# A change to a kernel

A Trainium2 kernel in raw Bass. Each change is traced through the code before it is run; then its result is given, and at the end why.

## The inputs

From the reference program:

~~~python
kernel_name = 'mk_adj_preln_d4_adj_r2_be23f4'
~~~

The reference program's inputs, by name, type and shape:

~~~text
x: float32 [16, 512, 384]
adj: bool [16, 512, 512]
L0_gnn_W: float32 [12, 384, 32]
L0_gnn_b: float32 [32]
L0_gnn_w_src: float32 [12, 32, 1]
L0_gnn_w_dst: float32 [12, 32, 1]
L0_gnn_H_w: float32 [384, 384]
L0_gnn_H_b: float32 [384]
L1_gnn_Wq: float32 [384, 384]
L1_gnn_bq: float32 [384]
L1_gnn_Wk: float32 [384, 384]
L1_gnn_bk: float32 [384]
L1_gnn_Wv: float32 [384, 384]
L1_gnn_bv: float32 [384]
L1_gnn_Wf: float32 [384, 384]
L1_gnn_bf: float32 [384]
L2_gnn_W: float32 [12, 384, 32]
L2_gnn_b: float32 [32]
L2_gnn_w_src: float32 [12, 32, 1]
L2_gnn_w_dst: float32 [12, 32, 1]
L2_gnn_H_w: float32 [384, 384]
L2_gnn_H_b: float32 [384]
L3_gnn_W: float32 [12, 384, 32]
L3_gnn_b: float32 [32]
L3_gnn_w_src: float32 [12, 32, 1]
L3_gnn_w_dst: float32 [12, 32, 1]
L3_gnn_H_w: float32 [384, 384]
L3_gnn_H_b: float32 [384]
~~~

## The kernel

This version passes the check below. Parts that the changes do not touch are left out, as marked.

~~~python
from contextlib import ExitStack
import concourse.bass as bass
from concourse import mybir
F32 = mybir.dt.float32
F32R = mybir.dt.float32r
BF16 = mybir.dt.bfloat16
U8 = mybir.dt.uint8
ALU = mybir.AluOpType
ACT = mybir.ActivationFunctionType
AX_X = mybir.AxisListType.X
P = 128
B = 16
N = 512
D = 384
NT = N // P
KC = D // P
H = 12
E = D // H
PAIRS = H // 2
MH = 6
MD = D // MH
EPS = 1e-5
# ... lines 23 to 33 stand in the diff
MPAIRS = MH // 2
MTASKS = (("hT", 0), ("hT", 1), ("hT", 2), ("q", 0), ("v", 0), ("k", 0), ("v", 1), ("q", 1), ("v", 2),
          ("k", 1), ("v", 3), ("q", 2), ("k", 2))
MT = len(MTASKS)
SPLIT = tuple(n for n, (kind, c) in enumerate(MTASKS) if kind in "qk")
TASK_AT = {10: 0, 11: 1, 12: 2, 13: 3, 14: 4, 16: 5, 17: 6, 19: 7, 21: 8, 22: 9}
LATE_AT = {0: 10, 1: 11, 3: 12}
M_FIRST = 6
AT_STATS = 5
TURN = 3
AT_PV = 9 + TURN
OUT_AT = {6: 0, 7: 1, 8: 2, 10: 3}
CUT = 11
def program(nc, x, adj, adj_t, gat_w, gat_bias, gat_ws, wq, wk, wv, wf, mha_bias, mha_bf, out, passes=("g0", "m", "g2")):
    ctx = ExitStack()
    with ctx:
        def sb(name, shape, dt=F32):
            return ctx.enter_context(nc.sbuf_tensor(name, shape, dt))
        def sem(name):
            return ctx.enter_context(nc.semaphore(name))
        xin = sb("xin", [P, 2, NT, D])
        hn = sb("hn", [P, NT, D])
        hnT = sb("hnT", [P, KC, N])
        hn1 = sb("hn1", [P, NT, D])
        skip = sb("skip", [P, 2, NT, D])
        with nc.sbuf_tensor("gate", [P, 2, NT, D], F32) as gate:
            pass
        q_parts = sb("q_parts", [P, MH, N], F32R)
        with nc.sbuf_tensor("vals", [P, 2, NT, H, 64], F32) as vals:
            pass
# ... lines 64 to 69 stand in the diff
        accT = sb("accT", [P, 2, N])
        rcp = sb("rcp", [P, NT, 2])
        o1 = sb("o1", [P, 2, NT, D])
        ex = sb("ex", [P, NT, D])
        res = sb("res", [P, NT, D])
        rows = sb("rows", [P, N])
        vrow = sb("vrow", [P, N])
        vparts = sb("vparts", [P, 2, N], F32R)
        maskb = sb("maskb", [P, 2, NT, N], U8)
        wcat = sb("wcat", [P, KC, 2 * D])
# ... lines 80 to 89 stand in the diff
        st6 = sb("st6", [P, NT, 6])
        mv = sb("mv", [P, NT, 2])
        veps = sb("veps", [P, NT])
        mhalf = sb("mhalf", [P, NT])
        minus1 = sb("minus1", [P, 1])
        rstd = sb("rstd", [P, NT])
        nmr = sb("nmr", [P, NT])
        dm = sb("dm", [P, 2])
        slope = sb("slope", [P, 1])
        low = sb("low", [P, 1])
        mwf = sb("mwf", [P, KC, D])
        negm = sb("negm", [P, 2, NT, N])
        mbias = sb("mbias", [P, 3, KC])
# ... lines 103 to 105 left out
        mwq, mwk = wcat[:, :, 0:D], wcat[:, :, D:2 * D]
        mwv = hb[:, 0:KC, :]
        mv_tile = skip
        probT = wts
        ctxT = thT
# ... lines 111 to 114 left out
        banks = [ctx.enter_context(nc.psum_tensor(f"bank{i}", [P, 512], F32))[:, :] for i in range(8)]
        vbc, acc, back, ring = banks[0:4], banks[4], banks[5], banks[6:8]
        s_ps, pt_ps, ctx_ps, mring, out_ps = banks[0:2], banks[2:4], banks[4], banks[5:7], banks[7]
# ... lines 118 to 120 left out
        w_in = sem("w_in")
        const_step = sem("const_step")
        waits_met = {e.engine: sem(n + "_waits_met") for n, e in (("dve", nc.vector), ("pool", nc.gpsimd), ("sp", nc.sync), ("act", nc.scalar))}
# ... lines 124 to 127 left out
        bias_step = sem("bias_step")
        bias_done = sem("bias_done")
# ... lines 130 to 142 left out
        task_free = sem("task_free")
# ... lines 144 to 164 left out
        m_bf_in = sem("m_bf_in")
        m_scaled = sem("m_scaled")
        m_bias_done = sem("m_bias_done")
        m_bias_step = sem("m_bias_step")
# ... lines 169 to 196 left out
        def first_graphs_stored(eng, graphs, n):
            if not isinstance(graphs, int) or graphs > 0:
# ... lines 199 to 234 left out
                        slot(i, s, p, True, 2)
                    for p in range(3):
                        slot(i + 1, 1 - s, p, True, 2)
            for p in range(3, PAIRS):
                slot(base + B - 2, 0, p, True, 1)
            for p in range(PAIRS):
                slot(base + B - 1, 1, p, True, 0)
            drain(base + B - 1, 1)
        @block.sync
        def _(sp):
            sp.sem_inc(stored, 1)
# ... lines 246 to 252 stand in the diff
                    sp.wait_ge(skip_ready, i + 1)
                    met(sp)
                    sp.dma_start(xin[:, s], nodes(src[k + 2])).then_inc(x_in[s], 16)
                def next_mask(i, k, s):
                    sp.wait_ge(wts_ready, i * H + H)
                    met(sp)
                    load_mask(s, adj_t[k + 2])
                def store(i, k):
                    sp.wait_ge(res_ready, i + 2)
                    met(sp)
                    sp.dma_start(nodes(out[k]), res[:, :, :]).then_inc(stored, 16)
                next_x(base, 0, 0)
                with sp.Fori(0, B // 2 - 2) as j:
                    for s in range(2):
                        k = j * 2 + s
                        next_mask(base + k, k, s)
                        next_x(base + k + 1, k + 1, 1 - s)
                        store(base + k, k)
                for k in range(B - 4, B):
                    if k + 2 < B:
                        next_mask(base + k, k, k % 2)
                    if k + 3 < B:
# ... lines 275 to 281 stand in the diff
                sp.dma_start(res[:, :, :], nodes(src[0])).then_inc(m_x_in, 16)
                def turn(i, s, more):
                    if more:
                        sp.wait_ge(m_hn_ready, i + 1)
                        met(sp)
                        sp.dma_start(xin[:, s], nodes(src[i + 2])).then_inc(x_in[s], 16)
                        sp.wait_ge(m_negm_ready, i + 1)
                        met(sp)
                        load_mask(s, adj[i + 2])
                    sp.wait_ge(m_out_read, i * NT + NT + 1)
                    met(sp)
                    sp.dma_start(nodes(out[i]), res[:, :, :]).then_inc(stored, 16)
                def next_x(i):
                    sp.wait_ge(stored, (i + before) * 16 + 17)
                    met(sp)
                    sp.dma_start(res[:, :, :], nodes(src[i + 1])).then_inc(m_x_in, 16)
                with sp.Fori(0, B // 2 - 1) as j:
# ... lines 299 to 304 left out
            walk(sp, gat, mha)
            total = {"g0": B, "g2": 2 * B, "m": B}
            sp.wait_ge(stored, 16 * sum(total[q] for q in passes) + 1)
        @block.tensor
        def _(pe):
            pe.wait_ge(const_done, 1)
            pe.sem_inc(back_done, 1)
            pe.sem_inc(m_pv_done, 1)
            pe.sem_inc(m_out_done, 1)
            def task(i, s, k):
# ... lines 315 to 344 stand in the diff
                else:
                    pe.wait_ge(task_free, i * TASKS + T_D + 1)
                    for t in range(NT):
                        last = nc.tensor.transpose(bank[:, t * P:(t + 1) * P], rows[:, t * P:(t + 1) * P], ident[:, :])
                last.then_inc(task_done, 1)
            def broadcast_v(i, s, a):
                if a == 0:
                    pe.wait_ge(vlo_ready, i + 1)
                if not (isinstance(i, int) and i == 0 and a < 4):
                    pe.wait_ge(wts_ready, i * H + a - 3)
                nc.tensor.matmul(vbc[a % 4][:, :], sel[:, a, :], vparts[:, s, :], start=True, stop=True).then_inc(vbc_done, 1)
            def weighted_sums(i, s, p):
                pe.wait_ge(vals_ready, i + 1)
                pe.wait_ge(wts_ready, i * H + 2 * p + 2)
                if not (isinstance(i, int) and i == 0 and p < 1):
# ... lines 360 to 363 left out
                                                wts[:, p % 2, a, t, :], start=t == 0, stop=t == NT - 1,
                                                tile_position=(0, 64 * a))
                last.then_inc(acc_done, 1)
            def turn_back(i, p):
                pe.wait_ge(acc_free, i * PAIRS + p + 2)
                if not (isinstance(i, int) and i == 0 and p < 1):
                    pe.wait_ge(o1_ready, i * PAIRS + p + 1)
                for t in range(NT):
                    last = nc.tensor.transpose(back[:, t * P:(t + 1) * P], accT[:, p % 2, t * P:(t + 1) * P], ident[:, :])
                last.then_inc(back_done, 1)
# ... lines 374 to 380 stand in the diff
                            pe.wait_ge(wprep_pool, layer + 1)
                            pe.wait_ge(sel_ready, 1)
                        if k == T_Z[-1]:
                            broadcast_v(i, s, 0)
                            broadcast_v(i, s, 1)
                        task(i, s, k)
                def slot(i, s, p, prev, nxt):
                    if p >= 1:
                        weighted_sums(i, s, p - 1)
                    elif prev:
                        weighted_sums(i - 1, 1 - s, PAIRS - 1)
# ... lines 392 to 394 left out
                    for n, k in enumerate(SLOT_TASKS[p]):
                        if nxt:
                            task(i + 1, 1 - s, k)
                        if n == 0 and p == PAIRS - 1 and nxt:
# ... lines 399 to 402 left out
                        elif n == 0 and prev:
# ... lines 404 to 408 left out
            def mha(src, before):
                def mtask(i, s, n):
                    kind, c = MTASKS[n]
                    bank = mring[n % 2]
                    if not (isinstance(i, int) and i == 0 and n < 2):
# ... lines 414 to 416 left out
                        elif n - 2 in SPLIT:
                            pe.wait_ge(m_split, i * len(SPLIT) + SPLIT.index(n - 2) + 1)
                    if kind == "hT":
                        if c == 0:
                            pe.wait_ge(m_hn_ready, i + 1)
                        for t in range(NT):
                            last = nc.tensor.transpose(bank[:, t * P:(t + 1) * P], hn[:, t, c * P:(c + 1) * P], ident[:, :])
                    elif kind == "v":
                        for k in range(KC):
                            last = nc.tensor.matmul(bank[:, 0:D], hnT[:, k, c * P:(c + 1) * P], mwv[:, k, :],
                                                    start=k == 0, stop=k == KC - 1)
                    else:
                        w = mwq if kind == "q" else mwk
                        if n == SPLIT[0]:
                            pe.wait_ge(m_task_free, i * MT + KC)
                        for k in range(KC):
                            last = nc.tensor.matmul(bank[:, :], w[:, k, c * P:(c + 1) * P], hnT[:, k, :],
                                                    start=k == 0, stop=k == KC - 1)
                    last.then_inc(m_task_done, 1)
                def score(i, u):
# ... lines 437 to 440 left out
                    if not (isinstance(i, int) and i == 0 and u < 2):
# ... lines 442 to 446 left out
                def turn_probs(i, u):
                    pe.wait_ge(m_prob_ready, i * UNITS + u + 1)
                    if not (isinstance(i, int) and i == 0 and u < 2):
                        pe.wait_ge(m_probT_ready, i * UNITS + u - 1)
                    for k in range(NT):
                        last = nc.tensor.transpose(pt_ps[u % 2][:, k * P:(k + 1) * P], probs[:, u % 3, k * P:(k + 1) * P], ident[:, :])
                    last.then_inc(m_turned, 1)
                def context(i, s, q):
                    pe.wait_ge(m_probT_ready, i * UNITS + 8 * q + 8)
                    if q == 0:
                        pe.wait_ge(m_task_free, i * MT + MTASKS.index(("v", NT - 1)) + 1)
                    pe.wait_ge(m_ctx_ready, i * MPAIRS + q + 1)
                    for k in range(NT):
                        for a in range(2):
                            h = 2 * q + a
                            last = nc.tensor.matmul(ctx_ps[64 * a:64 * a + 64, :], mv_tile[:, s, k, h * MD:(h + 1) * MD],
                                                    probT[:, (s + q) % 2, a, k, :], start=k == 0, stop=k == NT - 1,
                                                    tile_position=(0, 64 * a))
                    last.then_inc(m_pv_done, 1)
                def project(i, t):
                    if t == 0:
# ... lines 468 to 474 stand in the diff
                    last.then_inc(m_out_done, 1)
                def pre(i, s):
                    for n in range(M_FIRST):
                        if n == SPLIT[0]:
                            pe.wait_ge(m_scaled, 1)
                        mtask(i, s, n)
                    score(i, 0)
                def at(i, s, u, prev, nxt):
                    if u < UNITS - 1:
                        score(i, u + 1)
                    elif nxt:
                        score(i + 1, 0)
                    if nxt and u in TASK_AT:
                        mtask(i + 1, 1 - s, TASK_AT[u])
                    if prev and u in LATE_AT:
                        mtask(i, s, LATE_AT[u])
                    if not prev and u + M_FIRST < MT:
                        mtask(i, s, M_FIRST + u)
                    if prev and u in OUT_AT:
# ... lines 494 to 496 left out
                    elif prev:
# ... lines 498 to 500 left out
                    elif prev and (u + UNITS - AT_PV) // 8 == 2 and (u + UNITS - AT_PV) % 8 == 0:
# ... lines 502 to 511 left out
        def _(act):
            act.sem_inc(acc_free, 1)
            act.sem_inc(m_ctx_ready, 1)
            def load_first_graph(src, graphs, gat_graphs):
                if not isinstance(gat_graphs, int) or gat_graphs > 0:
                    act.wait_ge(skip_ready, gat_graphs)
                first_graphs_stored(act, graphs, 2)
                met(act)
                act.dma_start(xin[:, 0], nodes(src[0])).then_inc(x_in[0], 16)
            def load_second_graph(src):
                act.dma_start(xin[:, 1], nodes(src[1])).then_inc(x_in[1], 16)
            def normalize(i, s):
                act.wait_ge(nmr_ready, i + 1)
                act.wait_ge(hn_used, i) if not (isinstance(i, int) and i == 0) else None
                for t in range(NT):
                    last = nc.scalar.activation(hn[:, t, :], xin[:, s, t, :], ACT.Relu, bias=nmr[:, t:t + 1], scale=rstd[:, t:t + 1])
                last.then_inc(hn_ready, 1)
# ... lines 529 to 546 stand in the diff
                                                scale=slope[0:ROWS, 0:1])
                elif k == T_S:
                    last = nc.scalar.activation(vrow[0:ROWS, :], bank[0:ROWS, :], ACT.Relu, bias=dm[0:ROWS, 0:1])
                else:
                    by_head = bank.rearrange("p (t c r) -> p t c r", t=NT, c=4)
                    for tile, r in ((ucol[:, s, :, :], 0), (dcol[:, :, :], HC), (vals[:, s, :, :, E], HC)):
                        last = nc.scalar.activation(tile.rearrange("p t (c r) -> p t c r", c=KC),
                                                    by_head[:, :, 0:KC, r:r + HC], ACT.Copy)
                last.then_inc(task_free, 1)
                if k == T_S:
                    act.wait_ge(task_free, i * TASKS + T_S + 1)
                    nc.scalar.activation(vrow[0:ROWS, :], vrow[0:ROWS, :], ACT.Exp, scale=-0.8).then_inc(rows_ready, 1)
                    act.wait_ge(rows_ready, i + 1)
                    nc.scalar.activation(vparts[0:ROWS, s, :], vrow[0:ROWS, :], ACT.Copy).then_inc(vhi_ready, 1)
            def copy_acc(i, p):
                act.wait_ge(acc_done, i * PAIRS + p + 1)
                if not (isinstance(i, int) and i == 0 and p < 2):
                    act.wait_ge(back_done, i * PAIRS + p)
                nc.scalar.activation(accT[:, p % 2, :], acc[:, :], ACT.Copy).then_inc(acc_free, 1)
            def exps(i, s):
                act.wait_ge(o1_ready, i * PAIRS + PAIRS + 1)
                if not (isinstance(i, int) and i == 0):
                    act.wait_ge(res_ready, i + 1)
                nc.scalar.activation(ex[:, :, :], o1[:, s, :, :], ACT.Exp, bias=minus1[:, :]).then_inc(exp_done, 1)
            def gat(base, layer, src, off):
# ... lines 572 to 578 stand in the diff
                        act.wait_ge(const_done, 1)
                        nc.scalar.activation(sel[:, :, :], selF, ACT.Copy).then_inc(sel_ready, 1)
                    normalize(i, s)
                    for k in range(TASKS):
                        if k == T_HT[0]:
                            act.wait_ge(bias_done, layer + 1)
                        if k == T_D:
                            normalize(i + 1, 1 - s)
                            act.wait_ge(vals_cleared, layer + 1)
                        empty(i, s, k)
                def slot(i, s, p, prev, nxt):
                    if p == 2 and prev:
# ... lines 591 to 593 left out
                    elif prev:
                        copy_acc(i - 1, PAIRS - 1)
                    if nxt:
                        for k in SLOT_TASKS[p]:
                            empty(i + 1, 1 - s, k)
                    if nxt == 2 and p == 5:
# ... lines 600 to 604 left out
            def mha(src, before):
# ... lines 606 to 612 left out
                def normalize(i, s, tiles=range(NT)):
                    act.wait_ge(m_nmr_ready, i + 1)
                    for t in tiles:
                        last = nc.scalar.activation(hn[:, t, :], xin[:, s, t, :], ACT.Relu, bias=nmr[:, t:t + 1], scale=rstd[:, t:t + 1])
                    if tiles[-1] == NT - 1:
                        last.then_inc(m_hn_ready, 1)
                def empty(i, s, n):
                    kind, c = MTASKS[n]
                    bank = mring[n % 2]
                    act.wait_ge(m_task_done, i * MT + n + 1)
                    if kind == "hT":
                        last = nc.scalar.activation(hnT[:, c, :], bank[:, :], ACT.Copy)
                    elif kind == "v":
                        last = nc.scalar.activation(mv_tile[:, s, c, :], bank[:, 0:D], ACT.Copy)
                    else:
                        for a in range(2):
                            own = slice(64 * a, 64 * a + 64)
                            if kind == "q":
                                last = nc.scalar.activation(q_parts[own, 2 * c + a, :], bank[own, :], ACT.Identity,
                                                            bias=mbias[own, 0, c:c + 1])
                            else:
                                for to in (slice(0, 64), slice(64, P)):
                                    last = nc.scalar.activation(k_parts[to, 0, 2 * c + a, :], bank[own, :], ACT.Identity,
                                                                bias=mbias[own, 1, c:c + 1])
                    last.then_inc(m_task_free, 1)
                def double_low(i, n):
                    c = MTASKS[n][1]
                    act.wait_ge(m_split, i * len(SPLIT) + SPLIT.index(n) + 1)
                    for a in range(2):
                        own, other = slice(64 * a, 64 * a + 64), slice(64 * (1 - a), 64 * (1 - a) + 64)
                        last = nc.scalar.activation(k_parts[other, 1, 2 * c + a, :],
                                                    k_parts[own, 1, 2 * c + a, :].bitcast(F32), ACT.Copy)
                    last.then_inc(m_k_doubled, 1)
                def exp(i, u):
                    act.wait_ge(m_masked, i * UNITS + u + 1)
                    if not (isinstance(i, int) and i == 0 and u < 3):
                        act.wait_ge(m_prob_ready, i * UNITS + u - 2)
                    r = u % 3
                    nc.scalar.activation(expd[:, r, :], scores[:, r, :], ACT.Exp, bias=nmax[:, r:r + 1], scale=-1.0,
                                         accum_out=rsum[:, r:r + 1]).then_inc(m_exp_done, 1)
                def copy_ctx(i, q):
# ... lines 654 to 656 left out
                    nc.scalar.activation(ctxT[:, q, :], ctx_ps[:, :], ACT.Identity, bias=mbias[:, 2, q:q + 1]).then_inc(m_ctx_ready, 1)
# ... lines 658 to 665 left out
                def at(i, s, u, prev, nxt):
                    exp(i, u)
                    for due, n in tuple(TASK_AT.items()) + tuple(LATE_AT.items()):
                        if MTASKS[n][0] != "k" or (due + 3) % UNITS != u:
                            continue
                        if n in TASK_AT.values() and due + 3 < UNITS:
                            if nxt:
                                double_low(i + 1, n)
                        elif prev:
                            double_low(i, n)
                    if not prev and u >= 3 and M_FIRST + u - 3 < MT and MTASKS[M_FIRST + u - 3][0] == "k":
                        double_low(i, M_FIRST + u - 3)
                    if nxt and u == AT_STATS + 2:
                        normalize(i + 1, 1 - s, range(2))
                    if nxt and u == AT_STATS + 3:
                        normalize(i + 1, 1 - s, range(2, NT))
                    if nxt and u in TASK_AT:
                        empty(i + 1, 1 - s, TASK_AT[u])
                    if prev and u in LATE_AT:
                        empty(i, s, LATE_AT[u])
                    if not prev and u + M_FIRST < MT:
# ... lines 687 to 689 left out
                    elif prev and u == AT_PV + 16 - UNITS:
# ... lines 691 to 694 left out
        def _(dve):
# ... lines 696 to 700 left out
            nc.vector.memset(brow[:, :], 0.0)
            nc.vector.memset(onesb[:, :], 0.0)
# ... lines 703 to 706 left out
            for q in (Q0, Q1, Q2):
                nc.vector.memset(slope[q:q + HC, :], 0.8)
                nc.vector.memset(low[q:q + 2 * HC, :], -1.0)
            for q in (Q0, Q1):
                nc.vector.memset(onesb[q:q + 1, :], 1.0)
            nc.vector.memset(onesb[Q2:Q2 + 1, :], 1.0).then_inc(const_step, 1)
            dve.wait_ge(const_step, 2)
            for q in (Q0, Q1, Q2):
                last = nc.vector.memset(low[q:q + HC, :], 0.0)
            last.then_inc(const_step, 1)
            def ln_stats(s, loads, n, stats_done, aggr_done, var_done):
                dve.wait_ge(x_in[s], loads)
                for t in range(NT):
                    last = nc.vector.bn_stats(st6[:, t, :], xin[:, s, t, :])
                last.then_inc(stats_done, 1)
                dve.wait_ge(stats_done, n)
                met(dve)
                for t in range(NT):
                    last = nc.vector.bn_aggr(mv[:, t, :], st6[:, t, :])
# ... lines 726 to 746 stand in the diff
                                               op0=ALU.mult, op1=ALU.mult).then_inc(nmr_ready, 1)
            def dmax(i, s):
                d_bank = ring[(s * TASKS + T_D) % 2]
                dve.wait_ge(task_done, i * TASKS + T_D + 1)
                nc.vector.tensor_reduce(dm[0:ROWS, 0:1], d_bank[0:ROWS, :], AX_X, ALU.max).then_inc(dmax_done, 1)
                dve.wait_ge(dmax_done, i + 1)
                nc.vector.scalar_tensor_tensor(out=dm[0:ROWS, 1:2], in0=dm[0:ROWS, 0:1], scalar=-1.0, in1=slope[0:ROWS, :],
                                               op0=ALU.mult, op1=ALU.mult).then_inc(dmax_ready, 1)
            def v_low(i, s):
                dve.wait_ge(vhi_ready, i + 1)
                nc.vector.scalar_tensor_tensor(out=vparts[0:ROWS, s, :], in0=vparts[0:ROWS, s, :].bitcast(F32),
# ... lines 758 to 764 stand in the diff
            def weights(i, s, a):
                dve.wait_ge(vbc_done, i * H + a + 1)
                if a == 0:
                    dve.wait_ge(task_free, i * TASKS + T_COL + 1)
                if a % 2 == 0 and not (isinstance(i, int) and i == 0 and a < 4):
                    dve.wait_ge(acc_done, i * PAIRS + a // 2 - 1)
                for t in range(NT):
                    last = nc.vector.scalar_tensor_tensor(out=wts[:, a // 2 % 2, a % 2, t, :], in0=vbc[a % 4][:, :],
                                                          scalar=ucol[:, s, t, a:a + 1], in1=maskb[:, s, t, :],
                                                          op0=ALU.max, op1=ALU.mult)
                last.then_inc(wts_ready, 1)
            def divide(i, s, p):
# ... lines 777 to 781 left out
                nc.vector.tensor_tensor(o1[:, s, :, 2 * p * E:(2 * p + 2) * E].rearrange("p t (a e) -> p t a e", e=E),
                                        b4[:, :, :, 0:E], rcp[:, :, :].unsqueeze(3).to_broadcast([P, NT, 2, E]),
                                        ALU.mult).then_inc(o1_ready, 1)
            def finish(i, s, off):
# ... lines 786 to 790 left out
                nc.vector.tensor_tensor(ex[:, :, :], ex[:, :, :], gate[:, s, :, :], ALU.mult).then_inc(gated, 1)
                dve.wait_ge(gated, i + 1)
                dve.wait_ge(stored, (i + off) * 16 + 1)
                nc.vector.tensor_tensor(res[:, :, :], ex[:, :, :], skip[:, s, :, :], ALU.add).then_inc(res_ready, 1)
            def gat(base, layer, src, off):
                def nth(i, s):
                    return 8 * (i + off - s) + 16
                def pre(i, s):
                    stats(i, s)
                    neg_mean(i)
                    bias_rows(layer)
                    stats(i + 1, 1 - s)
                    neg_mean(i + 1)
# ... lines 804 to 817 stand in the diff
                    elif prev:
                        divide(i - 1, 1 - s, PAIRS + p - 2)
                    if p == 3 and nxt == 2:
                        stats(i + 2, s)
                    if p == 4 and nxt == 2:
                        neg_mean(i + 2)
                    if p == 5 and nxt:
                        v_low(i + 1, 1 - s)
                    weights(i, s, 2 * p + 1)
                    if p == 4 and nxt:
                        dmax(i + 1, 1 - s)
                    if p == 2 and prev:
                        finish(i - 1, 1 - s, off)
                def drain(i, s):
                    divide(i, s, PAIRS - 2)
                    divide(i, s, PAIRS - 1)
                    finish(i, s, off)
# ... lines 835 to 855 stand in the diff
                    dve.wait_ge(m_rstd_ready, i + 1)
                    nc.vector.scalar_tensor_tensor(out=nmr[:, :], in0=mv[:, :, 0], scalar=-1.0, in1=rstd[:, :],
                                                   op0=ALU.mult, op1=ALU.mult).then_inc(m_nmr_ready, 1)
                def split(i, n):
                    kind, c = MTASKS[n]
                    bank = mring[n % 2]
                    dve.wait_ge(m_task_free, i * MT + n + 1)
                    for a in range(2):
                        own, other = slice(64 * a, 64 * a + 64), slice(64 * (1 - a), 64 * (1 - a) + 64)
                        if kind == "q":
                            last = nc.vector.scalar_tensor_tensor(out=q_parts[other, 2 * c + a, :], in0=bank[own, :],
                                                                  scalar=mbias[own, 0, c:c + 1],
                                                                  in1=q_parts[own, 2 * c + a, :].bitcast(F32),
                                                                  op0=ALU.add, op1=ALU.subtract)
                        else:
                            last = nc.vector.scalar_tensor_tensor(out=k_parts[own, 1, 2 * c + a, :], in0=bank[own, :],
                                                                  scalar=mbias[own, 1, c:c + 1],
                                                                  in1=k_parts[own, 0, 2 * c + a, :].bitcast(F32),
                                                                  op0=ALU.add, op1=ALU.subtract)
                    last.then_inc(m_split, 1)
                def masked(i, s, u):
# ... lines 877 to 879 left out
                    if not (isinstance(i, int) and i == 0 and u < 3):
# ... lines 881 to 883 left out
                    nc.vector.tensor_tensor_reduce(out=scores[:, r, :], in0=s_ps[u % 2][:, :], in1=negm[:, s, u % NT, :],
                                                   scale=-1.0, scalar=3e38, op0=ALU.add, op1=ALU.min,
                                                   accum_out=nmax[:, r:r + 1]).then_inc(m_masked, 1)
                def invert(i, u):
                    dve.wait_ge(m_exp_done, i * UNITS + u + 1)
                    if not (isinstance(i, int) and i == 0 and u < 3):
                        dve.wait_ge(m_prob_ready, i * UNITS + u - 2)
                    nc.vector.reciprocal(rinv[:, u % 3:u % 3 + 1], rsum[:, u % 3:u % 3 + 1]).then_inc(m_rinv_ready, 1)
                def copy_probT(i, s, u):
# ... lines 893 to 895 left out
                    if u % 8 == 0 and not (isinstance(i, int) and i == 0 and q < 2):
# ... lines 897 to 899 left out
                def residual(i, t):
# ... lines 901 to 903 left out
                    nc.vector.tensor_tensor(res[:, t, :], out_ps[:, 0:D], res[:, t, :], ALU.add).then_inc(m_out_read, 1)
# ... lines 905 to 911 left out
                def at(i, s, u, prev, nxt):
# ... lines 913 to 915 left out
                    elif prev:
# ... lines 917 to 919 left out
                    elif prev:
                        copy_probT(i - 1, 1 - s, u - TURN - 1 + UNITS)
                    if prev and u in OUT_AT:
                        residual(i - 1, OUT_AT[u])
                    if nxt and TASK_AT.get(u - 2) in SPLIT:
                        split(i + 1, TASK_AT[u - 2])
                    if prev and TASK_AT.get(u - 2 + UNITS) in SPLIT:
                        split(i, TASK_AT[u - 2 + UNITS])
                    if prev and LATE_AT.get(u - 2) in SPLIT:
                        split(i, LATE_AT[u - 2])
                    if not prev and M_FIRST + u - 2 in SPLIT and u >= 2:
                        split(i, M_FIRST + u - 2)
                    if nxt and u == AT_STATS:
                        stats(i + 1, 1 - s)
                    if nxt and u == AT_STATS + 1:
# ... lines 935 to 944 left out
        def _(pool):
            made = [0]
            def link(ins):
                made[0] += 1
                ins.then_inc(pool_const, 1)
                pool.wait_ge(pool_const, made[0])
            link(nc.gpsimd.memset(ident[:, :], 0.0))
            link(nc.gpsimd.memset(selF, 0.0))
            link(nc.gpsimd.memset(wsd[:, :, :], 0.0))
            link(nc.gpsimd.memset(mhalf[:, :], -0.5))
            link(nc.gpsimd.affine_select(out=ident[:, :], in_=ident[:, :], compare_op=ALU.not_equal, fill=1.0,
                                         base=0, pattern=[[-1, P]], channel_multiplier=1))
            for first in (0, HC):
                by_row = selF.rearrange("p (c r) n -> p c r n", c=KC)
                link(nc.gpsimd.affine_select(out=by_row, in_=by_row, compare_op=ALU.not_equal, fill=1.0, base=-first,
                                             pattern=[[-32, KC], [-1, HC], [0, P]], channel_multiplier=1))
# ... lines 961 to 965 left out
            def skip_early(i, s):
                pool.wait_ge(hn_ready, i + 1)
                if not (isinstance(i, int) and i == 0):
                    pool.wait_ge(res_ready, i)
                nc.gpsimd.tensor_tensor(skip[:, s, :, :], xin[:, s, :, :], hn[:, :, :], ALU.add).then_inc(xh_done, 1)
                if not (isinstance(i, int) and i == 0):
                    pool.wait_ge(skip_ready, i)
                    met(pool)
                nc.gpsimd.tensor_scalar(hn1[:, :, :], hn[:, :, :], 1.0, 1.0, ALU.add, ALU.mult).then_inc(hn_used, 1)
            def skip_late(i, s):
                pool.wait_ge(task_free, i * TASKS + T_Z[-1] + 1)
                pool.wait_ge(hn_used, i + 1)
                met(pool)
                nc.gpsimd.tensor_scalar(gate[:, s, :, :], gate[:, s, :, :], 0.5, 0.5, ALU.mult, ALU.add).then_inc(gate_half, 1)
                pool.wait_ge(gate_half, i + 1)
                nc.gpsimd.tensor_tensor(hn1[:, :, :], hn1[:, :, :], gate[:, s, :, :], ALU.mult).then_inc(gate_prod, 1)
                pool.wait_ge(gate_prod, i + 1)
                pool.wait_ge(xh_done, i + 1)
                nc.gpsimd.tensor_tensor(skip[:, s, :, :], skip[:, s, :, :], hn1[:, :, :], ALU.subtract).then_inc(skip_ready, 1)
            def gat(base, layer, src, off):
                def pre(i, s):
                    rsqrt(i)
                    pool.wait_ge(rstd_ready, i + 1)
                    pool.wait_ge(w_in, 64 * (layer + 1))
                    met(pool)
                    for j in range(HC):
                        own = slice(E * j, E * j + E)
                        for first in (0, HC):
                            last = nc.gpsimd.tensor_copy(wsd[own, :, :, first + j], wcol[own, :, :])
                    last.then_inc(wprep_pool, 1)
                    pool.wait_ge(wprep_pool, layer + 1)
                    pool.wait_ge(hn_ready, i + 1)
                    rsqrt(i + 1)
                    skip_early(i, s)
                    nc.gpsimd.memset(vals[:, :, :, :, :], 0.0).then_inc(vals_cleared, 1)
                def slot(i, s, p, prev, nxt):
                    if p == 3 and nxt == 2:
                        rsqrt(i + 2)
                    if p == 0:
                        skip_late(i, s)
                    if p == 1 and nxt:
                        skip_early(i + 1, 1 - s)
                gat_slots(pool, base, pre, slot, lambda i, s: None)
            def mha(src, before):
                def rsqrt(i):
                    pool.wait_ge(m_var_ready, i + 1)
                    nc.gpsimd.tensor_tensor(rstd[:, :], veps[:, :], mhalf[:, :], ALU.pow).then_inc(m_rstd_ready, 1)
                def mask(i, s):
                    pool.wait_ge(mask_in[s], 8 * (i + before - s) + 16)
                    met(pool)
                    nc.gpsimd.tensor_scalar(negm[:, s, :, :], maskb[:, s, :, :], -1.0, -NEG, ALU.add, ALU.mult).then_inc(m_negm_ready, 1)
                def scale(i, u):
                    r = u % 3
                    pool.wait_ge(m_rinv_ready, i * UNITS + u + 1)
                    if not (isinstance(i, int) and i == 0 and u < 3):
                        pool.wait_ge(m_turned, i * UNITS + u - 2)
                    met(pool)
                    nc.gpsimd.tensor_scalar(probs[:, r, :], expd[:, r, :], rinv[:, r:r + 1], 1.0, ALU.mult, ALU.mult).then_inc(m_prob_ready, 1)
# ... lines 1024 to 1026 left out
                def at(i, s, u, prev, nxt):
                    if u >= 1:
                        scale(i, u - 1)
                    elif prev:
                        scale(i - 1, UNITS - 1)
                    if nxt and u == AT_STATS:
                        rsqrt(i + 1)
                    if nxt and u == AT_PV + 1:
# ... lines 1035 to 1037 left out
def layout(inputs):
# ... lines 1039 to 1043 left out
    return {
# ... lines 1045 to 1047 left out
        "gat_w": np.stack([np.concatenate([a(g + "W").transpose(1, 0, 2).reshape(D, D), a(g + "H_w").T], 1) for g in gat]),
        "gat_bias": np.stack([np.concatenate([np.tile(a(g + "b"), H), a(g + "H_b")])[None] for g in gat]),
        "gat_ws": np.stack([np.stack([a(g + "w_src").reshape(D), a(g + "w_dst").reshape(D)], 1) for g in gat]),
        "wq": a("L1_gnn_Wq"), "wk": a("L1_gnn_Wk"), "wv": a("L1_gnn_Wv"), "wf": a("L1_gnn_Wf"),
        "mha_bias": np.ascontiguousarray(np.stack([a("L1_gnn_" + n) for n in ("bq", "bk", "bv")]).reshape(3, KC, P).transpose(2, 0, 1)),
        "mha_bf": a("L1_gnn_bf")[None],
    }
def kernel(**inputs):
# ... lines 1056 to 1062 left out
    out = nc.dram_tensor("out", (B, N, D), mb.dt.float32, kind="ExternalOutput").ap()
# ... lines 1064 to 1066 left out
~~~

## The check

Each version is built for the chip and then run in the instruction-level simulator with its race detector on. The run must end, and the outputs must be finite and agree with the reference within bounds. A version can fail by a data race, a semaphore race, a deadlock, NaN or inf, wrong values, a read of memory that it has not written, or a refusal by the build. The simulator fills memory that was never written with NaN and refuses most reads of bytes that still belong to an earlier tile.

## Change 1, to the kernel above

~~~diff
--- before.py
+++ after.py
@@ -23,11 +23,12 @@
 NEG = -9000000000000000.0
 Q0, Q1, Q2, Q3 = 0, 32, 64, 96
 TASKS = 17
-T_HNT, T_H = 0, 3
-T_HT = (7, 9, 10)
-T_Z = (8, 12, 15, 16)
-T_D, T_S, T_COL = 11, 13, 14
-SLOT_TASKS = ((0, 1, 2), (3, 4), (5, 6), (7, 8, 9, 10), (11, 12, 13), (14, 15, 16))
+T_HNT = (0, 1, 2)
+T_HT = (4, 5, 6)
+T_H = (8, 12, 14, 16)
+T_Z = (3, 7, 10, 15)
+T_D, T_S, T_COL = 9, 11, 13
+SLOT_TASKS = ((0, 1, 2, 3), (4,), (5,), (6, 7, 8), (9, 10, 11, 12), (13, 14, 15, 16))
 HC = P // E
 ROWS = Q3
 UNITS = MH * NT
@@ -64,6 +65,7 @@
         k_parts = sb("k_parts", [P, 2, MH, N], F32R)
         hb = sb("hb", [P, NT, D])
         thT = sb("thT", [P, KC, N])
+        hbT = sb("hbT", [P, KC, N])
         ucol = sb("ucol", [P, 2, NT, H])
         dcol = sb("dcol", [P, NT, H])
         wts = sb("wts", [P, 2, 2, NT, N])
@@ -80,10 +82,10 @@
         wcol = sb("wcol", [P, KC, 2])
         wsd = sb("wsd", [P, KC, 2, 32])
         wts_row = wts[0:1, :, :, :, :].rearrange("p r a t n -> p (r a t n)")
-        biasf = wts_row[:, 0:6 * D].rearrange("p (k d) -> p k d", k=3)
-        biasp = wts_row[:, 6 * D:7 * D].bitcast(BF16).rearrange("p (k d) -> p k d", k=1)
-        brow = sb("brow", [P, 2 * D], BF16)
-        nb1 = sb("nb1", [P, 1])
+        biasf = wts_row[:, 0:3 * D].rearrange("p (k d) -> p k d", k=3)
+        biasp = wts_row[:, 3 * D:4 * D].bitcast(BF16)[:, 0:D]
+        brow = sb("brow", [P, D], BF16)
+        bcol = sb("bcol", [P, 1])
         onesb = sb("onesb", [P, P], BF16)
         ident = sb("ident", [P, P])
         sel = sb("sel", [P, H, P], F32R)
@@ -246,7 +248,7 @@
             def load_mask(s, src):
                 sp.dma_start(maskb[:, s], src.rearrange("(t p) n -> p t n", p=P)).then_inc(mask_in[s], 16)
             def gat(base, layer, src, off):
-                sp.dma_start(biasf[:, 0, :], gat_bias[layer]).then_inc(w_in, 16)
+                sp.dma_start(biasf[:, 0, :], gat_bias[layer, :, D:2 * D]).then_inc(w_in, 16)
                 load_mask(0, adj_t[0])
                 load_mask(1, adj_t[1])
                 def next_x(i, k, s):
@@ -275,7 +277,7 @@
                         next_x(base + k + 1, k + 1, 1 - k % 2)
                     store(base + k, k)
             def mha(src, before):
-                sp.dma_start(biasf[:, 0, 0:D], mha_bf).then_inc(m_bf_in, 16)
+                sp.dma_start(biasf[:, 0, :], mha_bf).then_inc(m_bf_in, 16)
                 load_mask(0, adj[0])
                 load_mask(1, adj[1])
                 first_graphs_stored(sp, before, B)
@@ -315,30 +317,33 @@
                 bank = ring[(s * TASKS + k) % 2]
                 if not (isinstance(i, int) and i == 0 and k < 2):
                     pe.wait_ge(task_free, i * TASKS + k - 1)
-                if k < T_H:
-                    if k == 0:
+                if k in T_HNT:
+                    c = T_HNT.index(k)
+                    if c == 0:
                         pe.wait_ge(hn_ready, i + 1)
                     for t in range(NT):
-                        last = nc.tensor.transpose(bank[:, t * P:(t + 1) * P], hn[:, t, k * P:(k + 1) * P], ident[:, :])
-                elif k < T_HT[0] or k in T_Z:
-                    is_h = k < T_HT[0]
-                    t = k - T_H if is_h else T_Z.index(k)
-                    cols = slice(0, D) if is_h else slice(D, 2 * D)
-                    if k == T_H:
-                        pe.wait_ge(task_free, i * TASKS + T_H)
-                    nc.tensor.matmul(bank[:, 0:D], onesb[:, :], brow[:, cols], start=True, stop=False)
+                        last = nc.tensor.transpose(bank[:, t * P:(t + 1) * P], hn[:, t, c * P:(c + 1) * P], ident[:, :])
+                elif k in T_Z:
+                    t = T_Z.index(k)
+                    if t == 0:
+                        pe.wait_ge(task_free, i * TASKS + T_HNT[-1] + 1)
+                    nc.tensor.matmul(bank[:, 0:D], onesb[:, :], brow[:, :], start=True, stop=False)
                     for c in range(KC):
-                        last = nc.tensor.matmul(bank[:, 0:D], hnT[:, c, t * P:(t + 1) * P], wcat[:, c, cols],
+                        last = nc.tensor.matmul(bank[:, 0:D], hnT[:, c, t * P:(t + 1) * P], wcat[:, c, D:2 * D],
                                                 start=False, stop=c == KC - 1)
                 elif k in T_HT:
-                    c = T_HT.index(k)
-                    if c == 0:
-                        pe.wait_ge(task_free, i * TASKS + k)
-                    for t in range(NT):
-                        last = nc.tensor.transpose(bank[:, t * P:(t + 1) * P], hb[:, t, c * P:(c + 1) * P], ident[:, :])
+                    cols = slice(T_HT.index(k) * P, (T_HT.index(k) + 1) * P)
+                    for c in range(KC):
+                        last = nc.tensor.matmul(bank[:, :], wcat[:, c, cols], hnT[:, c, :], start=c == 0, stop=c == KC - 1)
+                elif k in T_H:
+                    t = T_H.index(k)
+                    if t == 0:
+                        pe.wait_ge(task_free, i * TASKS + T_HT[-1] + 1)
+                    for c in range(KC):
+                        last = nc.tensor.transpose(bank[:, c * P:(c + 1) * P], hbT[:, c, t * P:(t + 1) * P], ident[:, :])
                 elif k in (T_D, T_S):
                     if k == T_D:
-                        pe.wait_ge(task_free, i * TASKS + k)
+                        pe.wait_ge(task_free, i * TASKS + T_HT[-1] + 1)
                     for c in range(KC):
                         last = nc.tensor.matmul(bank[32 * c:32 * c + 32, :], wsd[:, c, int(k == T_D), :], thT[:, c, :],
                                                 start=True, stop=True, tile_position=(0, 32 * c))
@@ -374,7 +379,7 @@
             def gat(base, layer, src, off):
                 def pre(i, s):
                     for k in range(TASKS):
-                        if k == T_H:
+                        if k == T_Z[0]:
                             pe.wait_ge(w_in, 64 * (layer + 1))
                             pe.wait_ge(bias_done, layer + 1)
                         if k == T_D:
@@ -468,7 +473,7 @@
                         pe.wait_ge(m_bias_done, 1)
                         pe.wait_ge(m_ctx_ready, i * MPAIRS + MPAIRS + 1)
                     pe.wait_ge(m_out_read, i * NT + t + 1)
-                    nc.tensor.matmul(out_ps[:, 0:D], onesb[:, :], brow[:, 0:D], start=True, stop=False)
+                    nc.tensor.matmul(out_ps[:, 0:D], onesb[:, :], brow[:, :], start=True, stop=False)
                     for c in range(KC):
                         last = nc.tensor.matmul(out_ps[:, 0:D], ctxT[:, c, t * P:(t + 1) * P], mwf[:, c, :],
                                                 start=False, stop=c == KC - 1)
@@ -529,18 +534,20 @@
             def empty(i, s, k):
                 bank = ring[(s * TASKS + k) % 2]
                 act.wait_ge(task_done, i * TASKS + k + 1)
-                if k < T_H:
-                    last = nc.scalar.activation(hnT[:, k, :], bank[:, :], ACT.Copy)
-                elif k < T_HT[0]:
-                    if k == T_H and not (isinstance(i, int) and i == 0):
+                if k in T_HNT:
+                    last = nc.scalar.activation(hnT[:, T_HNT.index(k), :], bank[:, :], ACT.Copy)
+                elif k in T_HT:
+                    c = T_HT.index(k)
+                    nc.scalar.activation(thT[:, c, :], bank[:, :], ACT.Tanh)
+                    last = nc.scalar.activation(hbT[:, c, :], bank[:, :], ACT.Identity, bias=bcol[:, :])
+                elif k in T_H:
+                    if k == T_H[0] and not (isinstance(i, int) and i == 0):
                         act.wait_ge(vals_ready, i)
-                    last = nc.scalar.activation(hb[:, k - T_H, :], bank[:, 0:D], ACT.Copy)
+                    last = nc.scalar.activation(hb[:, T_H.index(k), :], bank[:, 0:D], ACT.Copy)
                 elif k in T_Z:
                     if k == T_Z[0] and not (isinstance(i, int) and i == 0):
                         act.wait_ge(res_ready, i)
                     last = nc.scalar.activation(gate[:, s, T_Z.index(k), :], bank[:, 0:D], ACT.Tanh, scale=0.5)
-                elif k in T_HT:
-                    last = nc.scalar.activation(thT[:, T_HT.index(k), :], bank[:, :], ACT.Tanh, bias=nb1[:, :])
                 elif k == T_D:
                     act.wait_ge(dmax_ready, i + 1)
                     last = nc.scalar.activation(rows[0:ROWS, :], bank[0:ROWS, :], ACT.Exp, bias=dm[0:ROWS, 1:2],
@@ -572,7 +579,7 @@
                 load_first_graph(src, base + off, base)
                 act.dma_start(wcat[:, :, :], gat_w[layer].rearrange("(c p) n -> p c n", p=P)).then_inc(w_in, 16)
                 act.dma_start(wcol[:, :, :], gat_ws[layer].rearrange("(c p) s -> p c s", p=P)).then_inc(w_in, 16)
-                act.dma_start(nb1[:, :], gat_bias[layer, 0, 0:P].rearrange("(p o) -> p o", o=1)).then_inc(w_in, 16)
+                act.dma_start(bcol[:, :], gat_bias[layer, 0, 0:P].rearrange("(p o) -> p o", o=1)).then_inc(w_in, 16)
                 load_second_graph(src)
                 def pre(i, s):
                     if isinstance(i, int) and i == 0:
@@ -726,21 +733,22 @@
                 last.then_inc(aggr_done, 1)
                 dve.wait_ge(aggr_done, n)
                 nc.vector.tensor_scalar(veps[:, :], mv[:, :, 1], EPS, None, ALU.add).then_inc(var_done, 1)
-            def bias_rows(layer):
-                n = [layer * 6]
+            def three_parts(step, first, done):
+                n = [first]
                 def link(ins):
                     n[0] = n[0] + 1
-                    ins.then_inc(bias_step, 1)
-                    dve.wait_ge(bias_step, n[0])
-                dve.wait_ge(w_in, 64 * (layer + 1))
-                nc.vector.tensor_scalar(nb1[:, :], nb1[:, :], -1.0, -1.0, ALU.mult, ALU.add)
-                link(nc.vector.tensor_scalar(biasf[:, 0, 0:D], biasf[:, 0, 0:D], 1.0, None, ALU.add))
+                    ins.then_inc(step, 1)
+                    dve.wait_ge(step, n[0])
                 link(nc.vector.tensor_copy(brow[0:1, :], biasf[:, 0, :]))
                 link(nc.vector.tensor_tensor(biasf[:, 1, :], biasf[:, 0, :], brow[0:1, :], ALU.subtract))
-                link(nc.vector.tensor_copy(biasp[:, 0, :], biasf[:, 1, :]))
-                link(nc.vector.tensor_tensor(biasf[:, 2, :], biasf[:, 1, :], biasp[:, 0, :], ALU.subtract))
-                link(nc.vector.tensor_copy(brow[Q1:Q1 + 1, :], biasp[:, 0, :]))
-                nc.vector.tensor_copy(brow[Q2:Q2 + 1, :], biasf[:, 2, :]).then_inc(bias_done, 1)
+                link(nc.vector.tensor_copy(biasp, biasf[:, 1, :]))
+                link(nc.vector.tensor_tensor(biasf[:, 2, :], biasf[:, 1, :], biasp, ALU.subtract))
+                link(nc.vector.tensor_copy(brow[Q1:Q1 + 1, :], biasp))
+                nc.vector.tensor_copy(brow[Q2:Q2 + 1, :], biasf[:, 2, :]).then_inc(done, 1)
+            def bias_rows(layer):
+                dve.wait_ge(w_in, 64 * (layer + 1))
+                nc.vector.tensor_scalar(bcol[:, :], bcol[:, :], 1.0, None, ALU.add)
+                three_parts(bias_step, layer * 5, bias_done)
             def neg_mean(i):
                 dve.wait_ge(rstd_ready, i + 1)
                 nc.vector.scalar_tensor_tensor(out=nmr[:, :], in0=mv[:, :, 0], scalar=-1.0, in1=rstd[:, :],
@@ -758,7 +766,7 @@
                                                scalar=low[0:ROWS, :], in1=vrow[0:ROWS, :],
                                                op0=ALU.mult, op1=ALU.add).then_inc(vlo_ready, 1)
             def values(i, s):
-                dve.wait_ge(task_free, i * TASKS + T_COL + 1)
+                dve.wait_ge(task_free, i * TASKS + T_H[-1] + 1)
                 nc.vector.tensor_tensor(vals[:, s, :, :, 0:E], hb[:, :, :].rearrange("p t (a e) -> p t a e", e=E),
                                         dcol[:, :, :].unsqueeze(3).to_broadcast([P, NT, H, E]),
                                         ALU.mult).then_inc(vals_ready, 1)
@@ -804,14 +812,13 @@
                     dve.wait_ge(mask_in[s], nth(i, s))
                     dmax(i, s)
                     v_low(i, s)
-                    values(i, s)
                 def stats(i, s):
                     ln_stats(s, nth(i, s), i + 1, bn_stats_done, bn_aggr_done, var_ready)
                 def slot(i, s, p, prev, nxt):
                     if p == 0 and prev:
                         dve.wait_ge(mask_in[s], nth(i, s))
                     weights(i, s, 2 * p)
-                    if p == 0 and prev:
+                    if p == 0:
                         values(i, s)
                     if p >= 2:
                         divide(i, s, p - 2)
@@ -835,21 +842,11 @@
                 gat_slots(dve, base, pre, slot, drain)
             def mha(src, before):
                 def prepare_weights():
-                    made = [0]
-                    def link(ins):
-                        made[0] += 1
-                        ins.then_inc(m_bias_step, 1)
-                        dve.wait_ge(m_bias_step, made[0])
                     dve.wait_ge(m_w_in, 16 * 5)
                     nc.vector.tensor_scalar(mwq, mwq, 0.125, None, ALU.mult)
                     nc.vector.tensor_scalar(mbias[:, 0, :], mbias[:, 0, :], 0.125, None, ALU.mult).then_inc(m_scaled, 1)
                     dve.wait_ge(m_bf_in, 16)
-                    link(nc.vector.tensor_copy(brow[0:1, 0:D], biasf[:, 0, 0:D]))
-                    link(nc.vector.tensor_tensor(biasf[:, 1, 0:D], biasf[:, 0, 0:D], brow[0:1, 0:D], ALU.subtract))
-                    link(nc.vector.tensor_copy(biasp[:, 0, 0:D], biasf[:, 1, 0:D]))
-                    link(nc.vector.tensor_tensor(biasf[:, 2, 0:D], biasf[:, 1, 0:D], biasp[:, 0, 0:D], ALU.subtract))
-                    link(nc.vector.tensor_copy(brow[Q1:Q1 + 1, 0:D], biasp[:, 0, 0:D]))
-                    nc.vector.tensor_copy(brow[Q2:Q2 + 1, 0:D], biasf[:, 2, 0:D]).then_inc(m_bias_done, 1)
+                    three_parts(m_bias_step, 0, m_bias_done)
                 def stats(i, s):
                     ln_stats(s, 8 * (i + before - s) + 16, i + 1, m_stats_done, m_aggr_done, m_var_ready)
                 def neg_mean(i):
~~~

### Trace

1. The diff, hunk by hunk.
   - Task table: T_HNT 0-2, T_Z 3/7/10/15, T_HT 4-6, T_H 8/12/14/16, T_D 9, T_S 11, T_COL 13. SLOT_TASKS becomes (0-3),(4),(5),(6-8),(9-12),(13-16). TASKS stays 17.
   - New SBUF tensor `hbT`. `brow` is halved, `biasf`/`biasp` are re-cut in `wts`, and `nb1` becomes `bcol`.
   - Sync: the bias DMAs carry D elements.
   - Tensor `task`: T_HT becomes a matmul of `wcat` with `hnT`, and T_H becomes transposes of `hbT`. The `w_in`/`bias_done` waits move to T_Z[0]. `project` uses all of `brow`.
   - Scalar `empty`: T_HT writes `thT` and `hbT`, T_H writes `hb`, and Z moves earlier. The `bcol` DMA replaces the `nb1` DMA.
   - Vector: `three_parts` is shared by both bias paths. `values` waits on T_H[-1] and moves from `pre` to slot 0. `prepare_weights` is shortened.

2. Space. `hbT` is 3*512*4 = 6144 B and `brow` gives back 768 B, so growth is 5376 B.
   - xin 12288, hn 6144, hnT 6144, hn1 6144, skip 12288, gate/q_parts 12288, vals/k_parts 24576, hb 6144, thT 6144, hbT 6144: 98304.
   - ucol 384, dcol 192, wts 32768, accT 4096, rcp 32, o1 12288, ex 6144, res 6144: 160352.
   - rows 2048, vrow 2048, vparts 4096, maskb 4096, wcat 9216, wcol 24, wsd 768, brow 768, bcol 4, onesb 256, ident 512, sel 6144: 190332.
   - Statistics and small columns 212, mwf 4608, negm 16384, mbias 36: 211572.
   - The Trainium skill's SBUF page gives about 208 KiB usable, which leaves about 1,200 B. Lines 103-105 and 111-114 are left out, so the sum is not final. The printed tensors fit.

3. Bias shapes. `biasf` is [1, 3, 384] in wts floats 0-1151. `biasp` is the first 384 bf16 of floats 1152-1535. The DMA `gat_bias[layer, :, D:2 * D]` is [1, 384], as is `biasf[:, 0, :]`, and `brow[0:1, :]` is [1, 384]. `three_parts` makes five links, and `layer * 5` starts the second layer at 5, so each `bias_step` wait is for the exact running count. In the m pass the count starts at 0 on its own semaphore. `w_in` still receives 16 + 3*16 = 64 per layer. These agree.

4. Arithmetic. The old path formed h + (b+1), transposed it, and applied tanh with bias -(b+1), giving tanh(h). The new path applies Tanh to the raw product and adds `bcol` = b+1 for `hbT`. `bcol` holds 128 entries of a 32-periodic row and each chunk starts at a multiple of 128, so partition p has the right bias in all three chunks. T_HT's product is [128 columns of W, 512 nodes], one full bank. T_H's three transposes fill columns 0:384, which is what `hb` reads. The values are equivalent.

5. Is `hbT` written before T_H reads it? T_H[0] waits `i * TASKS + T_HT[-1] + 1` = 17i+7, met only after task 6 is emptied. Both task-6 activations sit on ScalarE, a strict FIFO, and the second carries the increment. Overwriting for i+1 follows task 16 of i, whose `task_done` the emptying of task 16 has awaited. `bcol` is changed on VectorE ahead of `bias_done`, and ScalarE waits `bias_done` at T_HT[0]. This closes.

6. Does the moved `values` close a cycle in `pre`? DVE slot 0 of graph 0 runs `weights(0, 0)` on vbc_done 1 and task_free 14, then `values` on task_free 17. PE issues broadcasts 0 and 1 before task 15, and both need only `vlo_ready` 1, which follows task 11. Tasks 15 and 16 then go through. In steady state T_H[0] of i+1 is emptied in slot 3 and waits `vals_ready` i+1, which slot 0 of graph i supplies. This is sound.

7. Z0 moved from old task 8 (old slot 3) to task 3, in slot 0. Emptying it includes `act.wait_ge(res_ready, i)` for its own graph. Which `finish` must that see? `store` waits `res_ready, i + 2` before sending graph i's result, and `exps(i)` waits `i + 1` before overwriting `ex`. These fit an initial increment of 1 followed by one per `finish`. The line that makes it is not printed. With that count, Z0 of graph g needs `finish(g-2)`, the last reader of `gate[:, s]`. Without the initial increment the wait would need even more.

8. First trips with those numbers.
   - Graph 0, slot 0: ACT empties tasks 0-3 of graph 1. Z0 needs res_ready >= 1, which the initial increment meets.
   - Graph 1, slot 0: ACT runs `copy_acc(0, 5)`, then empties tasks 0, 1, 2 and 3 of graph 2. Task 3 is Z0 and needs res_ready >= 2, that is `finish(0)`.
   - `finish(0)` is issued by DVE under `if p == 2 and prev:` in graph 1's slot 2.

   Can DVE get there while ACT stands at graph 1's slot 0?

9. In slot 2 DVE first meets `if p >= 2: divide(i, s, p - 2)`, which is divide(1, 0). It consumes pair 0 of graph 1 from the `back` bank. `turn_back(1, 0)` waits `acc_free, i * PAIRS + p + 2` = 8. `acc_free` has 1 at the start and six from graph 0, so 7 after `copy_acc(0, 5)`. The eighth comes from `copy_acc(1, 0)`. ACT's only copy in slot 0 is `copy_acc(i - 1, PAIRS - 1)`, so `copy_acc(1, 0)` belongs to a later slot, queued behind Z0's wait. The wait lines inside `divide` (777-781) are left out, so this path relies on it waiting for `turn_back`.

10. A second path supports the same result. `finish(0)` multiplies `ex`, produced by `exps(0)`. `exps(0)` waits `o1_ready` >= 7, so it needs divide(0, 5), which DVE runs in graph 1's slot 1. ACT's printed `if p == 2 and prev:` block covers the place for the exponential; its body (591-593) is left out. Whether there or at the slot's end, nothing printed between `copy_acc(0, 5)` and the emptying of task 3 in slot 0 issues it. ScalarE is a strict FIFO, so the later work cannot pass the wait.

11. Could another increment free ACT? `finish` is the only printed producer of `res_ready` beyond the implied initial one. An initial count of 2 would let `store(0)` send `res` before `finish(0)`. The old table put Z0 in slot 3, after slot 2's `finish`, so the wait was then satisfiable. SP, Pool and PE only wait behind this: `skip_early(2)` on Pool also needs res_ready 2.

12. Remaining places. `dmax` takes its bank from T_D by the same formula as PE's `task`, so `dmax` reads the bank PE wrote, and task 11 cannot overwrite it before task_free reaches 10. D and S lie in slot 4, ahead of `v_low` in slot 5. `dcol` for i+1 is written after H0's `vals_ready` wait. No earlier fault appears in graph 0.

13. Weighing. The space is tight but the printed sum fits, and the numerics agree. The decisive fault is ACT waiting in graph 1's slot 0 for `finish(0)`, while `finish(0)` needs ACT's own work of slots 1 and 2. It does not depend on timing. The forecast is a deadlock in the first gat pass.

Verdict before the run: it deadlocks (chance of passing: 4 in 100).

### Result

The version deadlocked.

~~~text
DeadlockException: Deadlock detected!
simulate(): machine quiescent with 9 timeline(s) still parked — deadlock:
  Core 0: DVE waits for PE, PE waits for ACT, ACT waits for DVE.
  The program has branches, so an instruction said to be still to come may never run.
  Core 0: DVE is stuck at I-6274 (Reciprocal, kernel.py:788): back_done (Sem144) is 7 and must be >= 8. PE I-589 (Matmult, kernel.py:377) adds 1 on each pass of its loop, and PE is stuck in that loop at I-809; 45 more instructions would add to it.
  Core 0: PE is stuck at I-809 (EventSemaphore, just before kernel.py:377): acc_free (Sem143) is 7 and must be >= 8. ACT I-4306 (Activation, kernel.py:572) adds 1 on each pass of its loop, and ACT is stuck in that loop at I-4407; 45 more instructions would add to it.
  Core 0: ACT is stuck at I-4407 (Activation, kernel.py:550): res_ready (Sem150) is 1 and must be >= 2. DVE I-6295 (TensorTensor, kernel.py:802) would add 1, but comes 11 instructions after I-6274, where DVE is stuck; 7 more instructions would add to it.
  Core 0: PL is stuck at I-8830 (TensorTensor, kernel.py:967): res_ready (Sem150) is 1 and must be >= 2. DVE I-6295 (TensorTensor, kernel.py:802) would add 1, but comes 11 instructions after I-6274, where DVE is stuck; 7 more instructions would add to it.
  C
~~~

## Trying a fix

Steps 8 and 9 found this: ACT's `res_ready` 1 below 2 is task 3 in graph 1's slot 0, PE's `acc_free` 7 below 8 is `turn_back(1, 0)`, DVE's `back_done` 7 is `divide(1, 0)`. Repair: Z0 back in slot 3, after the T_HT tasks. The message is cut.

~~~diff
--- before.py
+++ after.py
@@ -25,7 +25,7 @@
 TASKS = 17
 T_HNT = (0, 1, 2)
-T_HT = (4, 5, 6)
+T_HT = (3, 4, 5)
 T_H = (8, 12, 14, 16)
-T_Z = (3, 7, 10, 15)
+T_Z = (6, 7, 10, 15)
 T_D, T_S, T_COL = 9, 11, 13
 SLOT_TASKS = ((0, 1, 2, 3), (4,), (5,), (6, 7, 8), (9, 10, 11, 12), (13, 14, 15, 16))
@@ -326,6 +326,4 @@
                 elif k in T_Z:
                     t = T_Z.index(k)
-                    if t == 0:
-                        pe.wait_ge(task_free, i * TASKS + T_HNT[-1] + 1)
                     nc.tensor.matmul(bank[:, 0:D], onesb[:, :], brow[:, :], start=True, stop=False)
                     for c in range(KC):
@@ -334,4 +332,6 @@
                 elif k in T_HT:
                     cols = slice(T_HT.index(k) * P, (T_HT.index(k) + 1) * P)
+                    if k == T_HT[0]:
+                        pe.wait_ge(task_free, i * TASKS + T_HNT[-1] + 1)
                     for c in range(KC):
                         last = nc.tensor.matmul(bank[:, :], wcat[:, c, cols], hnT[:, c, :], start=c == 0, stop=c == KC - 1)
@@ -380,5 +380,5 @@
                 def pre(i, s):
                     for k in range(TASKS):
-                        if k == T_Z[0]:
+                        if k == T_HT[0]:
                             pe.wait_ge(w_in, 64 * (layer + 1))
                             pe.wait_ge(bias_done, layer + 1)
~~~

Z0 becomes task 6 in slot 3, behind the slot 2 work that `finish` needs. T_HT[0] now reads `hnT` and `wcat` first, so the `task_free`, `w_in` and `bias_done` waits move to it. H0 at 8 still waits for all of `hbT`, and SBUF space is unchanged. The remaining risk is a later fault hidden by the deadlock, such as one in left-out slot lines or in the tight space. A pass is likely. Chance of passing: 86 in 100.

The patched version passed the check.

The run confirms that the reordered table ends without deadlock, with no race and with right values; the patched version was not run on a chip. The patch cures the fault and keeps the `hbT` path. It gives up the early Z0: T_HT[0] to T_HT[2] now come before it. The `bias_done` wait now stands before T_HT[0] on PE, although PE first needs `brow` at Z0; that hunk was not tested alone.

## Why change 1 failed

The rule comes from the code: a wait must not stand ahead, on its own queue, of work that its producer needs. Before the change, Z0 was task 8, in slot 3, behind slot 2's `finish`, and that order protected `act.wait_ge(res_ready, i)`. A chip would hang too: the Trainium skill's PSUM page makes the ScalarE queue strict FIFO, and semaphore waits are real.

The trace in hindsight. The forecast was right, by the real cause; steps 7 to 9 decided it. Two remarks are false. Step 11 says that PE only waits behind the fault, but the message has PE as a link of the ring, as step 9 had it; SP and Pool are not in the ring. Step 9 says that DVE first meets `divide(i, s, p - 2)` in slot 2, but `weights(i, s, 2 * p)` stands before it; DVE got past that call, since the message has it stopped in `divide`. Neither changes the forecast. Step 7's initial `res_ready` increment, step 9's wait inside `divide` and the slot of copy_acc(1, 0) rested on left-out lines; the message bears them out. Step 10's second path is not shown by the message, since DVE stops earlier. Step 2's total stays unsure by its left-out lines, but the build accepted the size. The patched version passed with the same tensors, which agrees with steps 3 to 5 on shapes, arithmetic and the `hbT` order.

To carry over. When a task table is reordered in a slotted pipeline, check each moved task's waits against the slot in which the producer runs. If that producer needs later work from the same strict FIFO queue, the wait deadlocks.
